# A change to a kernel

A Trainium2 kernel in raw Bass. Each change is traced through the code before it is run; then its result is given, and at the end why.

## The inputs

From the reference program:

~~~python
kernel_name = 'mk_macaron_d4_jaxref_r8_8a83c4'
~~~

The reference program's inputs, by name, type and shape:

~~~text
L0_attn_x: float32 [8, 512, 128]
L0_attn_Wqkv: float32 [384, 128]
L0_attn_bqkv: float32 [384]
L0_attn_Wr: float32 [257, 8]
L0_attn_br: float32 [257]
L0_ffn_gate_w: float32 [8, 128]
L0_ffn_experts_gate_up: float32 [8, 352, 128]
L0_ffn_experts_down: float32 [8, 128, 176]
L0_ffn_shared_gate_w: float32 [352, 128]
L0_ffn_shared_up_w: float32 [352, 128]
L0_ffn_shared_down_w: float32 [128, 352]
L0_ffn_shared_expert_gate_w: float32 [1, 128]
L1_attn_Wq: float32 [128, 128]
L1_attn_Wk: float32 [128, 128]
L1_attn_Wv: float32 [128, 1024]
L1_attn_Wo: float32 [1024, 128]
L1_ffn_in_proj_w: float32 [384, 128]
L1_ffn_in_proj_b: float32 [384]
L1_ffn_out_w: float32 [128, 128]
L1_ffn_out_b: float32 [128]
L1_ffn_ln1_g: float32 [128]
L1_ffn_ln1_b: float32 [128]
L1_ffn_router_w: float32 [8, 128]
L1_ffn_router_b: float32 [8]
L1_ffn_w1: float32 [8, 128, 128]
L1_ffn_b1: float32 [8, 128]
L1_ffn_w2: float32 [8, 128, 128]
L1_ffn_b2: float32 [8, 128]
L1_ffn_ln2_g: float32 [128]
L1_ffn_ln2_b: float32 [128]
L2_attn_Wq: float32 [128, 128]
L2_attn_Wv: float32 [128, 128]
L2_attn_Wc: float32 [128, 128]
L2_attn_Wp1: float32 [128, 128]
L2_attn_Wp2: float32 [128, 128]
L2_attn_identity: float32 [128]
L2_ffn_router_w: float32 [8, 128]
L2_ffn_expert_fc: float32 [8, 128, 512]
L2_ffn_expert_proj: float32 [8, 128, 512]
L3_attn_Wq: float32 [16, 8, 128]
L3_attn_bq: float32 [16, 8]
L3_attn_Wk: float32 [16, 8, 128]
L3_attn_bk: float32 [16, 8]
L3_attn_Wv: float32 [16, 8, 128]
L3_attn_bv: float32 [16, 8]
L3_attn_Wo: float32 [128, 128]
L3_attn_bo: float32 [128]
L3_ffn_router_w: float32 [64, 128]
L3_ffn_w_gate: float32 [64, 128, 96]
L3_ffn_w_up: float32 [64, 128, 96]
L3_ffn_w_down: float32 [64, 96, 128]
L3_ffn_ws_gate_up: float32 [128, 192]
L3_ffn_ws_down: float32 [96, 128]
~~~

## The kernel

This version passes the check below. Parts that the changes do not touch are left out, as marked.

~~~python
import numpy as np
import concourse.bass as bass
from concourse import mybir
from contextlib import ExitStack
F32 = mybir.dt.float32
BF16 = mybir.dt.bfloat16
U32 = mybir.dt.uint32
I32 = mybir.dt.int32
ALU = mybir.AluOpType
ACT = mybir.ActivationFunctionType
AX = mybir.AxisListType
NB, T, D = 8, 512, 128
N = NB * T
# ... lines 14 to 16 left out
class PoolDmaCount:
    def __init__(self, sem, base):
        self.sem, self.base = sem, base
    def wait(self, eng, n):
        eng.wait_ge(self.sem, self.base + n)
# ... lines 22 to 30 left out
    def sb(self, name, shape, dt=F32):
        return self.ctx.enter_context(self.nc.sbuf_tensor(f"{self.name}_{name}", shape, dt))
    def ps(self, name, shape=(128, 512), dt=F32):
        return self.ctx.enter_context(self.nc.psum_tensor(f"{self.name}_{name}", list(shape), dt))
    def sem(self, name):
        s = self.ctx.enter_context(self.nc.semaphore(f"{self.name}_{name}"))
        self.sems.append(s)
        return s
# ... lines 39 to 58 left out
def load_tiles(eng, dst, dram, b, permuted, sem):
    v = token_rows(dram, permuted)
    for k in range(TILES):
        src = v[bass.ds(b * TILES + k, 1)]
# ... lines 63 to 66 left out
def store_tiles(eng, dram, src, b, permuted, sem):
    v = token_rows(dram, permuted)
    for k in range(TILES):
        dst = v[bass.ds(b * TILES + k, 1)]
# ... lines 71 to 76 left out
def prep(nc, name, W, src, xnt, xn=None, permuted=False, affine=None, route=None, eps=1e-5):
    with Stage(nc, name) as st:
# ... lines 79 to 86 left out
        ident = st.sb("ident", [128, 128])
        psY = [st.ps(f"psY{i}") for i in range(2)]
# ... lines 89 to 120 left out
        y_done = st.sem("y_done")
# ... lines 122 to 128 left out
        paced = st.sem("paced")
# ... lines 130 to 139 left out
        with nc.Block() as block:
            @block.sync
            def _(sp):
                sp.dma_start(ident[:], W["ident"]).then_inc(const_in, 16)
# ... lines 144 to 150 left out
                with sp.Fori(0, NB // 2) as i:
# ... lines 152 to 156 left out
            def _(pool):
                pool.memset(half[:], -0.5).then_inc(half_set, 1)
                pool.wait_ge(half_set, 1)
                with pool.Fori(0, NB // 2) as i:
                    for s in range(2):
# ... lines 162 to 164 left out
                        if xn is not None:
                            pool.wait_ge(y_done, b + 1)
# ... lines 167 to 170 left out
                if xn is not None:
                    for s in range(2):
                        y_stored[s].wait(pool, NB // 2 * 64)
            @block.vector
            def _(v):
                v.sem_inc(x_free, 2)
                v.wait_ge(const_in, 16 * NCONST)
                with v.Fori(0, NB // 2) as i:
                    STEPS = [0]
                    PER = 2 * (3 + (2 if affine else 0)) + (2 * route["steps"] if route else 0)
                    def link(ins):
# ... lines 182 to 184 left out
                        v.sem_inc(paced, 1)
                    for s in range(2):
# ... lines 187 to 194 left out
                        v.tensor_scalar(vare[:, s], mv[:, s, :, 1], eps, None, ALU.add).then_inc(var_done, 1)
                        v.wait_ge(rstd_done, b + 1)
                        if not affine:
                            v.wait_ge(yT_ready, b + 1)
                            if xn is not None:
                                y_stored[s].wait(v, i * 64)
# ... lines 201 to 205 left out
                        if affine:
# ... lines 207 to 210 left out
                            if xn is not None:
                                y_stored[s].wait(v, i * 64)
                            link(v.tensor_tensor(z[:, s], y[:, s], o, ALU.add))
                        v.sem_inc(y_done, 1)
# ... lines 215 to 218 left out
                        link(v.tensor_tensor(lg[:], L, rb[:].unsqueeze(1).to_broadcast([128, TILES, R]), ALU.add))
# ... lines 220 to 224 left out
                        link(v.tensor_reduce(sm[:], ex[:], AX.X, ALU.add))
# ... lines 226 to 234 left out
                        if kind == "top2":
                            v.tensor_tensor(m0[:], iota[:], bc(fi[:, :, 0], E), ALU.is_equal)
                            link(v.tensor_tensor(m1[:], iota[:], bc(fi[:, :, 1], E), ALU.is_equal))
                            link(v.tensor_tensor(m0[:], m0[:], m1[:], ALU.add))
                            v.tensor_tensor(gt[:, :, 0:E], m0[:], pr[:], ALU.mult)
                            link(v.tensor_scalar(sg[:], sg[:], 1.0, None, ALU.add))
# ... lines 241 to 259 left out
            def _(pe):
# ... lines 261 to 264 left out
                with pe.Fori(0, NB // 2) as i:
                    for s in range(2):
                        b = i * 2 + s
                        out = z if affine else y
                        pe.wait_ge(y_done, b + 1)
                        pe.wait_ge(yT_copied, b + 1)
                        for k in range(TILES):
                            ins = pe.transpose(psY[s][:, k * 128:(k + 1) * 128], out[:, s, k], ident[:])
                        ins.then_inc(yT_ready, 1)
                        if route:
# ... lines 275 to 282 left out
                            for k in range(TILES):
                                ins = pe.transpose(psG[s][0:G * R, k * 128:(k + 1) * 128], parts[:, s, k], ident[:])
                            ins.then_inc(gates_turned, 1)
            @block.scalar
            def _(a):
# ... lines 288 to 294 left out
                with a.Fori(0, NB // 2) as i:
                    for s in range(2):
# ... lines 297 to 301 left out
                        a.copy(yT[:, s], psY[s][:]).then_inc(yT_copied, 1)
                        a.wait_ge(yT_copied, b + 3)
                        a.dma_start(xnt[:, bass.ds(b * T, T)], yT[:, s]).then_inc(yT_stored[s], 16)
                        if route:
# ... lines 306 to 314 left out
                            a.dma_start(route["table"][0:G * R, bass.ds(b * T, T)], gT[:, s]).then_inc(gates_stored[s], 16)
# ... lines 316 to 324 left out
def moe(nc, name, W, kind, X, xnt, table, hn=None, permuted=False):
# ... lines 326 to 330 left out
    with Stage(nc, name) as st:
# ... lines 332 to 368 left out
        up_done = st.sem("up_done")
        act_done = st.sem("act_done")
        mid_done = st.sem("mid_done")
        down_done = st.sem("down_done")
# ... lines 373 to 377 left out
        paced = st.sem("paced")
# ... lines 379 to 383 left out
        with nc.Block() as block:
            @block.sync
            def _(sp):
# ... lines 387 to 396 left out
                with sp.Fori(0, NB // 2) as i:
                    for s in range(2):
                        b = i * 2 + s
                        sp.wait_ge(in_free, b + 1)
                        sp.dma_start(xT[:, s], xnt[:, bass.ds(b * T, T)]).then_inc(x_in[s], 16)
                        sp.dma_start(g32[:, s], table[0:GR, bass.ds(b * T, T)]).then_inc(x_in[s], 16)
# ... lines 403 to 407 left out
            def _(pool):
# ... lines 409 to 412 left out
                with pool.Fori(0, NB // 2) as i:
# ... lines 414 to 420 left out
                for s in range(2):
                    stored[s].wait(pool, 64 * (NB // 2))
            @block.tensor
            def _(pe):
                pe.sem_inc(in_free, 2)
                pe.sem_inc(down_done, 2)
                pe.wait_ge(const_in, 16 * NCON[kind])
                pe.wait_ge(sel_cast, 1)
                with pe.Fori(0, NB // 2) as i:
                    for s in range(2):
# ... lines 431 to 436 left out
                        def up(c):
                            m = rows[c]
                            if kind == "L2":
# ... lines 440 to 445 left out
                                pe.matmul(psG[c % 2][:], w1[:, c * 128:(c + 1) * 128], xm[:, c // 4 % 2],
                                          start=True, stop=True).then_inc(up_done, 1)
# ... lines 448 to 452 left out
                            rep(c, m).then_inc(up_done, 1)
                        def down(c):
# ... lines 455 to 462 left out
                            ins.then_inc(down_done, 1)
# ... lines 464 to 474 left out
            def _(a):
                with a.Fori(0, NB // 2) as i:
                    for s in range(2):
                        b = i * 2 + s
                        for c in range(C):
                            m = rows[c]
                            a.wait_ge(up_done, b * C + c + 1)
# ... lines 482 to 492 left out
            def _(v):
# ... lines 494 to 498 left out
                with v.Fori(0, NB // 2) as i:
                    STEPS = [0]
                    PER = 2 * {"L0": C, "L1": 6, "L2": 0}[kind]
                    def link(ins):
# ... lines 503 to 505 left out
                        v.sem_inc(paced, 1)
                    for s in range(2):
# ... lines 508 to 511 left out
                        for c in range(C):
                            m = rows[c]
                            if kind == "L2" and c % 4 == 0:
                                e = c // 4
                                v.wait_ge(rep_done, b * 8 + e + 1)
                                if e >= 2:
                                    v.wait_ge(up_done, b * C + 4 * (e - 1))
# ... lines 519 to 522 left out
                            v.wait_ge(down_done, b * C + c + 1)
# ... lines 524 to 532 left out
                        stored[s].wait(v, i * 64)
                        O = psO[s][:].rearrange("p (k d) -> p k d", k=TILES)
                        if kind != "L1":
                            v.scalar_tensor_tensor(out=xo[:, s], in0=O, scalar=0.5, in1=xt[:, s],
                                                   op0=ALU.mult, op1=ALU.add).then_inc(out_done, 1)
                        else:
                            link(v.tensor_tensor(y2[:], O, hx[:, s], ALU.add))
# ... lines 540 to 545 left out
                            v.tensor_scalar(vare[:], mv[:, :, 1], 1e-5, None, ALU.add).then_inc(var_done, 1)
# ... lines 547 to 552 left out
                            link(v.tensor_tensor(y2[:], y2[:], gb[:, 1:2, :].to_broadcast([128, TILES, D]), ALU.add))
                            v.scalar_tensor_tensor(out=xo[:, s], in0=y2[:], scalar=0.5, in1=xt[:, s],
                                                   op0=ALU.mult, op1=ALU.add).then_inc(out_done, 1)
# ... lines 556 to 559 left out
def attention(nc, name, W, kind, xnt, S, X, out):
    key = {"rel": "A0", "block": "A1", "causal": "A2", "plain": "A3"}[kind]
    DV = 64 if kind == "causal" else HD
    VW = HEADS * DV
# ... lines 564 to 566 left out
    added = kind != "plain"
# ... lines 568 to 572 left out
    with Stage(nc, name) as st:
        ident = st.sb("ident", [128, 128])
# ... lines 575 to 578 left out
        wv = st.sb("wv", [128, VW])
# ... lines 580 to 598 left out
        psT = [st.ps(f"psT{i}") for i in range(2)]
        psO = [st.ps("psO", [128, 512 * OB])] if wide else [st.ps(f"psO{i}") for i in range(2)]
        if added:
# ... lines 602 to 629 left out
        turned = st.sem("turned")
# ... lines 631 to 643 left out
        paced = st.sem("paced")
# ... lines 645 to 652 left out
        with nc.Block() as block:
            @block.sync
            def _(sp):
                def const(dst, src):
                    sp.dma_start(dst, src).then_inc(const_in, 16)
                const(ident[:], W["ident"])
# ... lines 659 to 662 left out
                const(wv[:], W[f"{key}_wv"])
# ... lines 664 to 675 left out
                with sp.Fori(0, NB // 2) as i:
                    for s in range(2):
                        b = i * 2 + s
                        sp.wait_ge(in_free, b + 1)
                        sp.dma_start(xT[:, s], xnt[:, bass.ds(b * T, T)]).then_inc(x_in[s], 16)
                        sp.wait_ge(res_free, b + 1)
                        load_tiles(sp, xt[:, s], X, b, False, res_in[s])
                        if kind == "rel":
                            for u in range(U):
# ... lines 685 to 690 left out
                                row = S["PR"][bass.ds(b * U + u, 1)]
# ... lines 692 to 694 left out
            def _(pool):
# ... lines 696 to 700 left out
                with pool.Fori(0, NB // 2) as i:
# ... lines 702 to 705 left out
                for s in range(2):
                    stored[s].wait(pool, 64 * (NB // 2))
            @block.tensor
            def _(pe):
                pe.sem_inc(in_free, 2)
                pe.wait_ge(const_in, 16 * NCN)
                with pe.Fori(0, NB // 2) as i:
                    for s in range(2):
                        b = i * 2 + s
                        pe.wait_ge(x_in[s], i * 16 + 16)
                        for j in range(QK + NV):
# ... lines 717 to 730 left out
                            else:
# ... lines 732 to 734 left out
                                ins = pe.matmul(psP[j % 2][:, 0:w], xT[:, s, k * 128:(k + 1) * 128],
                                                wv[:, c * 512:c * 512 + w], start=True, stop=True)
# ... lines 737 to 741 left out
                        def scores(u):
                            it, h = divmod(u, PERT)
                            if u >= 2:
                                if added:
# ... lines 746 to 766 left out
                        def turn(u):
# ... lines 768 to 771 left out
                            for j in range(width(it) // 128):
                                ins = pe.transpose(psT[u % 2][:, j * 128:(j + 1) * 128],
                                                   p[:, u % 3, j * 128:(j + 1) * 128], ident[:])
                            ins.then_inc(turned, 1)
# ... lines 776 to 800 left out
                        def turn_values(it):
# ... lines 802 to 804 left out
                            for m in range(4):
                                ins = pe.transpose(psP[1][:, m * 128:(m + 1) * 128], oU[:, it % 2, m * 128:(m + 1) * 128],
                                                   ident[:])
                            ins.then_inc(tile_turned, 1)
                        def turn_output(it):
                            n = b * TILES + it
                            pe.wait_ge(tile_scaled, n + 1 + 1)
                            for c in range(OT):
# ... lines 813 to 816 left out
                                ins = pe.transpose(psP[c // 4][:, c % 4 * 128:(c % 4 + 1) * 128],
                                                   o[:, it % 2, c * 128:(c + 1) * 128], ident[:])
# ... lines 819 to 840 left out
            def _(a):
                a.wait_ge(const_in, 16 * NCN)
                a.wait_ge(queries_zero, 1)
                with a.Fori(0, NB // 2) as i:
                    for s in range(2):
# ... lines 846 to 860 left out
                        for u in range(U):
                            it, h = divmod(u, PERT)
                            a.wait_ge(max_done, b * U + u + 1)
                            if u >= 3:
                                a.wait_ge(turned, b * U + u - 2)
                            src = t[:, u % 3] if added else psS[u % 2][:]
# ... lines 867 to 877 left out
            def _(v):
# ... lines 879 to 887 left out
                with v.Fori(0, NB // 2) as i:
# ... lines 889 to 894 left out
                    for s in range(2):
                        b = i * 2 + s
                        for j in (1, 3, 4, 5, 6, 7):
                            v.wait_ge(proj_done, b * (QK + NV) + j + 1)
                            m = j % 4
                            if j < 4:
                                for g in range(4):
                                    r = slice(32 * g, 32 * g + 32)
                                    ins = v.tensor_scalar(q[r, m, g], psP[1][r], bq[r, m:m + 1], None, ALU.add)
                                ins.then_inc(qk_copied, 1)
                            else:
                                v.tensor_scalar(k_[:, m], psP[j % 2][:], bk[:, m:m + 1], -(HD ** -0.5), ALU.add,
# ... lines 907 to 912 left out
                        if kind != "causal":
                            for n in range(NV):
                                j = QK + n
                                v.wait_ge(proj_done, b * (QK + NV) + j + 1)
                                v.tensor_tensor(va[:, n, :, 0:HD], psP[j % 2][:, 0:VW].rearrange("p (h d) -> p h d", h=HEADS),
                                                bv[:].rearrange("p (h d) -> p h d", h=HEADS), ALU.add).then_inc(v_copied, 1)
                        def lowest(u):
# ... lines 920 to 922 left out
                            if added and u >= 3:
# ... lines 924 to 928 left out
                            elif block_kind:
                                link(v.tensor_tensor(t[:, u % 3], psS[u % 2][:], mask[:], ALU.add))
# ... lines 931 to 933 left out
                            else:
# ... lines 935 to 939 left out
                                v.sem_inc(paced, 1)
                                v.tensor_tensor_reduce(out=t[:, u % 3, 0:L], in0=psS[u % 2][:, 0:L], in1=plus, scale=1.0,
                                                       scalar=3e38, op0=ALU.add, op1=ALU.min,
# ... lines 943 to 945 left out
                        def copy_turned(u):
                            it, h = divmod(u, PERT)
                            v.wait_ge(turned, b * U + u + 1)
                            v.tensor_copy(pT[:, u % 2, 0:width(it)], psT[u % 2][:, 0:width(it)]).then_inc(turned_copied, 1)
# ... lines 950 to 953 left out
                        def scale_tile(it):
# ... lines 955 to 964 left out
                            if kind == "rel":
                                v.wait_ge(res_in[s], i * 64 + 64)
                                stored[s].wait(v, i * 64)
                                v.wait_ge(tile_scaled, n + 1 + 1)
                                v.tensor_tensor(xo[:, s, it], o[:, it % 2], xt[:, s, it], ALU.add).then_inc(out_done, 1)
# ... lines 970 to 976 left out
                        def finish_tile(it):
# ... lines 978 to 980 left out
                            stored[s].wait(v, i * 64)
                            if kind == "causal":
                                v.tensor_tensor(xo[:, s, it], psP[0][:, 0:D], xt[:, s, it], ALU.add).then_inc(out_done, 1)
                            else:
                                link(v.tensor_tensor(xo[:, s, it], psP[0][:, 0:D], bo[:], ALU.add))
                                v.tensor_tensor(xo[:, s, it], xo[:, s, it], xt[:, s, it], ALU.add).then_inc(out_done, 1)
# ... lines 987 to 1005 left out
def polar(nc, name, W, PT):
    with Stage(nc, name) as st:
        ident = st.sb("ident", [128, 128])
# ... lines 1009 to 1036 left out
        with nc.Block() as block:
            @block.sync
            def _(sp):
                sp.dma_start(ident[:], W["ident"]).then_inc(const_in, 16)
# ... lines 1041 to 1055 left out
            def _(pe):
# ... lines 1057 to 1070 left out
                for first, count in ((0, GROW), (GROW, SETTLE)):
                    with pe.Fori(first, first + count) as i:
# ... lines 1073 to 1080 left out
            def _(v):
                v.wait_ge(const_in, 80)
                for m in range(2):
                    v.tensor_tensor(sq[:], w0[:, m, 0], w0[:, m, 0], ALU.mult).then_inc(dve, 1)
                    v.wait_ge(dve, 2 * m + 1)
                    v.tensor_reduce(rows[:, m:m + 1], sq[:], AX.X, ALU.add).then_inc(dve, 1)
# ... lines 1087 to 1091 left out
                v.tensor_scalar(aI[:, 0], ident[:], QUINTIC[0], None, ALU.mult).then_inc(dve, 1)
                v.tensor_scalar(aI[:, 1], ident[:], CUBIC[0], None, ALU.mult).then_inc(dve, 1)
                v.wait_ge(dve, 6)
                for ph, (first, count, (_, cb, cc)) in enumerate(((0, GROW, QUINTIC), (GROW, SETTLE, CUBIC))):
                    with v.Fori(first, first + count) as i:
# ... lines 1097 to 1100 left out
                        for m in range(2):
                            v.wait_ge(gram_copied, n + 1 + m)
                            v.scalar_tensor_tensor(out=c_[:, m], in0=a[:, m], scalar=cb, in1=aI[:, ph], op0=ALU.mult,
                                                   op1=ALU.add).then_inc(dve, 1)
                        for m in range(2):
                            v.wait_ge(square_ready, n + 1 + m)
                            v.wait_ge(dve, n + 6 + 1 + m)
                            v.scalar_tensor_tensor(out=b_[:, m], in0=psA[m][:, 1], scalar=cc, in1=c_[:, m], op0=ALU.mult,
                                                   op1=ALU.add).then_inc(poly_ready, 1)
# ... lines 1110 to 1112 left out
def scan_attention(nc, name, W, xnt, X, PT):
    LEVELS = 9
    size = [513] + [256 >> k for k in range(LEVELS)]
    with Stage(nc, name) as st:
        wq = st.sb("wq", [128, 128])
        wv = st.sb("wv", [128, 128])
# ... lines 1119 to 1137 left out
        psY = [st.ps(f"psY{i}") for i in range(2)]
        combines = []
        def add(left, right, out, m, need):
            nb = min(NB, max(1, T // m))
            for b0 in range(0, NB, nb):
                combines.append((left[:, b0:b0 + nb], right[:, b0:b0 + nb], out[:, b0:b0 + nb], nb, m, need))
        for k in range(LEVELS):
# ... lines 1145 to 1147 left out
            add(lev[k][:, :, 0:2 * m:2], lev[k][:, :, 1:2 * m:2], out, m, need)
        DOWN = len(combines)
        for k in range(LEVELS - 1, -1, -1):
# ... lines 1151 to 1156 left out
            add(res[:, :, l0:l0 + 2 * w * (m - 1) + 1:2 * w], lev[k][:, :, 2:2 * m + 1:2],
# ... lines 1158 to 1181 left out
        with nc.Block() as block:
            @block.sync
            def _(sp):
                sp.dma_start(wq[:], W["S_wq"]).then_inc(const_in, 16)
                sp.dma_start(wv[:], W["S_wv"]).then_inc(const_in, 16)
# ... lines 1187 to 1191 left out
                with sp.Fori(0, NB // 2) as i:
                    for s in range(2):
                        b = i * 2 + s
                        sp.wait_ge(in_free, b + 1)
                        sp.dma_start(xT[:, s], xnt[:, bass.ds(b * T, T)]).then_inc(x_in[s], 16)
                with sp.Fori(0, NB // 2) as i:
# ... lines 1198 to 1202 left out
            def _(pool):
                pool.memset(eps[:], 1e-8).then_inc(eps_set, 1)
                with pool.Fori(0, NB // 2) as i:
# ... lines 1206 to 1209 left out
                for s in range(2):
                    stored[s].wait(pool, 64 * (NB // 2))
            @block.tensor
            def _(pe):
# ... lines 1214 to 1217 left out
                with pe.Fori(0, NB // 2) as i:
                    for s in range(2):
# ... lines 1220 to 1224 left out
                        pe.matmul(psP[1][:], wv[:], xT[:, s], start=True, stop=True).then_inc(v_ready, 1)
# ... lines 1226 to 1251 left out
                with pe.Fori(0, NB // 2) as i:
                    for s in range(2):
# ... lines 1254 to 1256 left out
                        for k in range(TILES):
                            ins = pe.matmul(psY[s][:, k * D:(k + 1) * D], g[:, s, k * 128:(k + 1) * 128], wc[:],
# ... lines 1259 to 1261 left out
            def _(a):
                a.wait_ge(eps_set, 1)
                with a.Fori(0, NB) as b:
                    a.wait_ge(q_ready, b + 1)
                    a.copy(seq[:, bass.ds(b, 1), 1:513], psP[0][:].unsqueeze(1)).then_inc(q_copied, 1)
# ... lines 1267 to 1277 left out
            def _(v):
# ... lines 1279 to 1281 left out
                with v.Fori(0, NB) as b:
                    v.wait_ge(v_ready, b + 1)
                    v.tensor_copy(val[:, bass.ds(b, 1), :], psP[1][:].unsqueeze(1)).then_inc(v_copied, 1)
# ... lines 1285 to 1299 left out
                with v.Fori(0, NB // 2) as i:
                    for s in range(2):
                        b = i * 2 + s
                        v.tensor_tensor(g[:, s].unsqueeze(1), res[:, bass.ds(b, 1), 1:513], val[:, bass.ds(b, 1), :],
# ... lines 1304 to 1306 left out
                        stored[s].wait(v, i * 64)
                        v.tensor_tensor(xo[:, s], psY[s][:].rearrange("p (k d) -> p k d", k=TILES), xt[:, s],
                                        ALU.add).then_inc(out_done, 1)
                        v.wait_ge(out_done, b + 1)
                        v.sem_inc(out_free, 1)
EX, FX, CAP = 64, 96, 64
ROWX = D + EX
def route64(nc, name, W, xnt, XW, X, SLOT):
    with Stage(nc, name) as st:
        ident = st.sb("ident", [128, 128])
        wr = st.sb("wr", [128, EX])
        wsg = st.sb("wsg", [128, 2 * FX])
        wsd = st.sb("wsd", [FX, D])
        ramp = st.sb("ramp", [EX, N])
        slot_no = st.sb("slot_no", [EX, CAP])
# ... lines 1322 to 1324 left out
        lg = st.sb("lg", [128, TILES, EX])
        mx = st.sb("mx", [128, TILES])
        ex = st.sb("ex", [128, TILES, EX])
        sm = st.sb("sm", [128, TILES])
        ri = st.sb("ri", [128, TILES])
        pr = st.sb("pr", [128, TILES, EX])
        left = st.sb("left", [128, TILES, EX])
        v8 = st.sb("v8", [128, TILES, 8])
        mk = st.sb("mk", [128, 2, TILES, EX])
        wt = st.sb("wt", [128, 2, TILES, EX])
        sg = st.sb("sg", [FX, T])
        h = st.sb("h", [FX, T])
        order = [st.sb(f"order{j}", [EX, N]) for j in range(2)]
        top = st.sb("top", [EX, CAP])
        none = st.sb("none", [EX, CAP])
        tok = st.sb("tok", [EX, CAP])
        toki = st.sb("toki", [EX, CAP], I32)
# ... lines 1342 to 1364 left out
        paced = st.sem("paced")
        slots_done = st.sem("slots_done")
        slots_stored = st.sem("slots_stored")
        with nc.Block() as block:
            @block.sync
            def _(sp):
                for dst, src in ((ident, "ident"), (wr, "L3_router"), (wsg, "L3_wsg"), (wsd, "L3_wsd"), (ramp, "L3_ramp")):
                    sp.dma_start(dst[:], W[src]).then_inc(const_in, 16)
                sp.dma_start(slot_no[:], W["iota8"][0:EX, 0:CAP]).then_inc(const_in, 16)
                sp.dma_start(X[N:N + CAP], W["zero_rows"][:, 0:D]).then_inc(const_in, 16)
                sp.dma_start(XW[N:N + CAP], W["zero_rows"]).then_inc(const_in, 16)
                with sp.Fori(0, NB // 2) as i:
                    for s in range(2):
                        b = i * 2 + s
                        sp.wait_ge(in_free, b + 1)
                        sp.dma_start(xT[:, s], xnt[:, bass.ds(b * T, T)]).then_inc(x_in[s], 16)
# ... lines 1381 to 1386 left out
            def _(pool):
                wide = XW[0:N, D:ROWX].rearrange("(g p) c -> g p c", p=128)
                with pool.Fori(0, NB // 2) as i:
                    for s in range(2):
                        b = i * 2 + s
                        pool.wait_ge(chosen, b + 1)
                        for k in range(TILES):
                            pool.dma_start(wide[bass.ds(b * TILES + k, 1)].rearrange("o p c -> (o p) c"),
# ... lines 1395 to 1397 left out
                for s in range(2):
                    stored[s].wait(pool, 64 * (NB // 2))
                    w_stored[s].wait(pool, 64 * (NB // 2))
            @block.tensor
            def _(pe):
                pe.wait_ge(const_in, 128)
                with pe.Fori(0, NB // 2) as i:
                    for s in range(2):
# ... lines 1406 to 1408 left out
                        for k in range(TILES):
                            ins = pe.matmul(psL[:, k * EX:(k + 1) * EX], xT[:, s, k * 128:(k + 1) * 128], wr[:], start=True,
                                            stop=True)
                        ins.then_inc(logits_ready, 1)
                        pe.matmul(psG[0:FX], wsg[:, 0:FX], xT[:, s], start=True, stop=True)
                        pe.matmul(psU[0:FX], wsg[:, FX:2 * FX], xT[:, s], start=True, stop=True).then_inc(shared_ready, 1)
# ... lines 1415 to 1420 left out
                        pe.sem_inc(paced, 1)
                        for k in range(TILES):
                            ins = pe.transpose(psM[0:EX, k * 128:(k + 1) * 128], mk[:, s, k], ident[:])
                        ins.then_inc(choice_turned, 1)
            @block.scalar
            def _(a):
                with a.Fori(0, NB // 2) as i:
                    for s in range(2):
                        b = i * 2 + s
                        a.wait_ge(shifted, b + 1)
                        a.activation(ex[:], lg[:], ACT.Exp).then_inc(exps_done, 1)
                        a.wait_ge(shared_ready, b + 1)
                        a.activation(sg[:], psG[0:FX], ACT.Silu).then_inc(silu_done, 1)
            @block.vector
            def _(v):
                v.sem_inc(in_free, 2)
                v.sem_inc(out_done, 1)
                v.sem_inc(choice_turned, 1)
                v.wait_ge(const_in, 128)
                with v.Fori(0, NB // 2) as i:
                    STEPS = [0]
                    PER = 2 * 9
                    def link(ins):
                        STEPS[0] += 1
                        ins.then_inc(dve, 1)
                        v.wait_ge(dve, i * PER + STEPS[0])
                        v.sem_inc(paced, 1)
                    for s in range(2):
                        b = i * 2 + s
                        v.wait_ge(logits_ready, b + 1)
                        L = psL[:, 0:TILES * EX].rearrange("p (k e) -> p k e", k=TILES)
                        link(v.tensor_reduce(mx[:], L, AX.X, ALU.max))
                        v.tensor_tensor(lg[:], L, bc(mx[:], EX), ALU.subtract).then_inc(shifted, 1)
                        v.wait_ge(exps_done, b + 1)
                        link(v.tensor_reduce(sm[:], ex[:], AX.X, ALU.add))
                        link(v.reciprocal(ri[:], sm[:]))
                        link(v.tensor_tensor(pr[:], ex[:], bc(ri[:], EX), ALU.mult))
                        for k in range(TILES):
                            ins = v.max(v8[:, k], pr[:, k])
                        link(ins)
                        for k in range(TILES):
                            ins = v.match_replace(left[:, k], v8[:, k], pr[:, k], -1.0)
                        v.tensor_reduce(sm[:], v8[:], AX.X, ALU.add)
                        link(ins)
                        v.wait_ge(choice_turned, b + 1)
                        w_stored[s].wait(v, i * 64)
                        link(v.tensor_scalar(mk[:, s], left[:], 0.0, None, ALU.is_lt))
                        link(v.reciprocal(ri[:], sm[:]))
                        link(v.tensor_tensor(left[:], pr[:], mk[:, s], ALU.mult))
                        v.tensor_tensor(wt[:, s], left[:], bc(ri[:], EX), ALU.mult).then_inc(chosen, 1)
                        v.wait_ge(silu_done, b + 1)
                        v.tensor_tensor(h[:], sg[:], psU[0:FX], ALU.mult).then_inc(h_done, 1)
                        v.wait_ge(choice_turned, b + 1 + 1)
                        v.tensor_tensor(order[0][:, bass.ds(b * T, T)], psM[0:EX], ramp[:, bass.ds(b * T, T)],
                                        ALU.mult).then_inc(choice_kept, 1)
                        v.wait_ge(shared_out, b + 1)
                        v.wait_ge(res_in[s], i * 64 + 64)
                        stored[s].wait(v, i * 64)
                        v.scalar_tensor_tensor(out=xo[:, s], in0=psO[:].rearrange("p (k d) -> p k d", k=TILES), scalar=0.5,
                                               in1=xt[:, s], op0=ALU.mult, op1=ALU.add).then_inc(out_done, 1)
                        v.wait_ge(out_done, b + 1 + 1)
                        v.wait_ge(choice_kept, b + 1)
                        v.sem_inc(in_free, 1)
                assert STEPS[0] == PER, (STEPS[0], PER)
                done = PER * (NB // 2)
                for c in range(CAP // 8):
                    part = top[:, 8 * c:8 * c + 8]
                    v.max(part, order[c % 2][:]).then_inc(dve, 1)
                    v.wait_ge(dve, done + 2 * c + 1)
                    v.match_replace(order[1 - c % 2][:], part, order[c % 2][:], 0.0).then_inc(dve, 1)
                    v.wait_ge(dve, done + 2 * c + 2)
                done += 2 * (CAP // 8)
                v.tensor_scalar(none[:], top[:], 0.0, None, ALU.is_equal).then_inc(dve, 1)
                v.wait_ge(dve, done + 1)
                v.tensor_tensor(none[:], none[:], slot_no[:], ALU.mult).then_inc(dve, 1)
                v.wait_ge(dve, done + 2)
                v.tensor_tensor(tok[:], none[:], top[:], ALU.subtract).then_inc(dve, 1)
                v.wait_ge(dve, done + 3)
                v.tensor_scalar(toki[:], tok[:], float(N), None, ALU.add).then_inc(slots_done, 1)
def experts64(nc, name, W, XW, X, SLOT):
# ... lines 1501 to 1510 stand in the diff
        y = st.sb("y", [CAP, 4, D])
        psT = [st.ps(f"psT{s}") for s in range(2)]
        psH = [st.ps(f"psH{s}") for s in range(2)]
# ... lines 1514 to 1520 stand in the diff
        up_done = st.sem("up_done")
        silu_done = st.sem("silu_done")
        h_done = st.sem("h_done")
        down_done = st.sem("down_done")
        picked = st.sem("picked")
        y_done = st.sem("y_done")
        added = st.pool_dma_sem(16 * EX)
        paced = st.sem("paced")
        with nc.Block() as block:
            @block.sync
            def _(sp):
                sp.dma_start(ident[:], W["ident"]).then_inc(const_in, 16)
                with sp.Fori(0, EX // 4) as i:
                    for s in range(4):
# ... lines 1535 to 1567 stand in the diff
                pe.wait_ge(const_in, 16)
                with pe.Fori(0, EX // 4) as i:
                    for s in range(4):
                        e = i * 4 + s
# ... lines 1572 to 1584 stand in the diff
                    for s in range(4):
                        e = i * 4 + s
                        a.wait_ge(up_done, e + 1)
# ... lines 1588 to 1607 stand in the diff
RW = 511
def skewed(row, base, n):
    full = row.rearrange("o n -> (o n)")
    sub = full[base:base + 128 * (RW - 1)].rearrange("(p w) -> p w", w=RW - 1)
    return sub[:, 0:n]
def relative(nc, name, W, xnt, PR):
    U = TILES * HEADS
    with Stage(nc, name) as st:
        wq = st.sb("wq", [128, 4, 128])
        bq = st.sb("bq", [128, 4])
        wrel = st.sb("wrel", [128, 4, RW + 1])
        xT = st.sb("xT", [128, 2, T])
        q = st.sb("q", [128, 4, T])
        rp = st.sb("rp", [128, 4, RW])
        psP = [st.ps(f"psP{i}") for i in range(2)]
        psR = [st.ps(f"psR{i}") for i in range(4)]
        const_in = st.sem("const_in")
        x_in = [st.sem(f"x_in{s}") for s in range(2)]
        in_free = st.sem("in_free")
        proj_done = st.sem("proj_done")
        q_copied = st.sem("q_copied")
        rel_ready = st.sem("rel_ready")
        rel_copied = st.sem("rel_copied")
        rel_stored = [st.sem(f"rel_stored{j}") for j in range(4)]
        with nc.Block() as block:
            @block.sync
            def _(sp):
                sp.dma_start(wq[:].rearrange("p a b -> p (a b)"), W["A0_wq"]).then_inc(const_in, 16)
                sp.dma_start(bq[:], W["A0_bq"]).then_inc(const_in, 16)
                sp.dma_start(wrel[:], W["A0_wrel"].rearrange("p (g w) -> p g w", g=4)).then_inc(const_in, 16)
                with sp.Fori(0, NB // 2) as i:
                    for s in range(2):
                        b = i * 2 + s
                        sp.wait_ge(in_free, b + 1)
                        sp.dma_start(xT[:, s], xnt[:, bass.ds(b * T, T)]).then_inc(x_in[s], 16)
                        for u in range(U):
                            sp.wait_ge(rel_copied, b * U + u + 1 + 1)
                            dst = PR[bass.ds(b * U + u, 1), 0:128 * RW].rearrange("o (p w) -> (o p) w", w=RW)
                            sp.dma_start(dst, rp[:, u % 4]).then_inc(rel_stored[u % 4], 16)
                for j in range(4):
                    sp.wait_ge(rel_stored[j], NB * U // 4 * 16 + 16)
            @block.tensor
            def _(pe):
                pe.sem_inc(in_free, 2)
                pe.wait_ge(const_in, 48)
                with pe.Fori(0, NB // 2) as i:
                    for s in range(2):
                        b = i * 2 + s
                        pe.wait_ge(x_in[s], i * 16 + 16)
                        for m in range(4):
                            if m >= 2:
                                pe.wait_ge(q_copied, b * 4 + m - 1)
                            ins = pe.matmul(psP[m % 2][:], wq[:, m], xT[:, s], start=True, stop=True)
                            ins.then_inc(proj_done, 1)
                        pe.wait_ge(q_copied, b * 4 + 4)
                        pe.sem_inc(in_free, 1)
                        for u in range(U):
                            it, h = divmod(u, HEADS)
                            m, g = divmod(h, 4)
                            if u >= 4:
                                pe.wait_ge(rel_copied, b * U + u - 3 + 1)
                            else:
                                pe.wait_ge(rel_copied, b * U + 1)
                            pe.matmul(psR[u % 4][:], q[:, m, it * 128:(it + 1) * 128], wrel[:, g],
                                      start=True, stop=True).then_inc(rel_ready, 1)
            @block.vector
            def _(v):
                v.wait_ge(const_in, 48)
                with v.Fori(0, NB // 2) as i:
                    for s in range(2):
                        b = i * 2 + s
                        for m in range(4):
                            v.wait_ge(proj_done, b * 4 + m + 1)
                            v.tensor_scalar(q[:, m], psP[m % 2][:], bq[:, m:m + 1], None, ALU.add).then_inc(q_copied, 1)
            @block.scalar
            def _(a):
                a.sem_inc(rel_copied, 1)
                for j in range(4):
                    a.sem_inc(rel_stored[j], 16)
                with a.Fori(0, NB // 2) as i:
                    for s in range(2):
# ... lines 1689 to 1725 left out
def stage_L3_ffn(nc, W, X, S):
    prep(nc, "p7", W, X, S["XNT"], xn=S["XW"][0:N, 0:D])
    route64(nc, "r3", W, S["XNT"], S["XW"], S["Xfull"], S["SLOT"])
    experts64(nc, "e3", W, S["XW"], S["Xfull"], S["SLOT"])
# ... lines 1730 to 1749 left out
def program(nc, W, out, stages):
    full = nc.dram_tensor("X", [N + CAP, D], F32).ap()
    X = full[0:N]
    S = {
        "Xfull": full,
        "XW": nc.dram_tensor("XW", [N + CAP, ROWX], F32).ap(),
        "SLOT": nc.dram_tensor("SLOT", [EX, CAP], I32).ap(),
        "PT": nc.dram_tensor("PT", [2, 128, 128], F32).ap(),
        "XNT": nc.dram_tensor("XNT", [D, N], F32).ap(),
        "XN": nc.dram_tensor("XN", [N, D], F32).ap(),
        "H": nc.dram_tensor("H", [N, D], F32).ap(),
        "Y": nc.dram_tensor("Y", [N, D], F32).ap(),
        "PR": nc.dram_tensor("PR", [NB * TILES * HEADS, 128 * RW + 128], F32).ap(),
        "GT": nc.dram_tensor("GT", [27, N], F32).ap(),
# ... lines 1764 to 1772 left out
def layout(inputs):
# ... lines 1774 to 1776 left out
    w["ident"] = np.eye(128, dtype=f)
# ... lines 1778 to 1811 left out
    w["L3_ramp"] = np.broadcast_to(N - np.arange(N, dtype=f), (EX, N))
    w["L3_wgu"] = np.stack([I["L3_ffn_w_gate"], I["L3_ffn_w_up"]], 2).transpose(1, 0, 2, 3)
    w["L3_wd"] = I["L3_ffn_w_down"]
    w["zero_rows"] = np.zeros((CAP, ROWX), f)
# ... lines 1816 to 1865 left out
    arrays, W = {}, {}
    for name, a in layout(inputs).items():
        arrays[f"in_{name}_dram"] = a
        W[name] = nc.dram_tensor(f"in_{name}_dram", a.shape, mybir.dt.from_np(a.dtype), kind="ExternalInput").ap()
# ... lines 1870 to 1873 left out
~~~

## The check

Each version is built for the chip and then run in the instruction-level simulator with its race detector on. The run must end, and the outputs must be finite and agree with the reference within bounds. A version can fail by a data race, a semaphore race, a deadlock, NaN or inf, wrong values, a read of memory that it has not written, or a refusal by the build. The simulator fills memory that was never written with NaN and refuses most reads of bytes that still belong to an earlier tile.

## Change 1, to the kernel above

~~~diff
--- before.py
+++ after.py
@@ -1501,10 +1501,10 @@
     with Stage(nc, name) as st:
         ident = st.sb("ident", [128, 128])
         idx = st.sb("idx", [CAP, 4, 1], I32)
-        xg = st.sb("xg", [CAP, 2, ROWX])
+        xg = st.sb("xg", [CAP, 4, ROWX])
         xgT = st.sb("xgT", [128, 2, CAP])
-        wgu = st.sb("wgu", [128, 2, 2, FX])
-        wd = st.sb("wd", [FX, 2, D])
+        wgu = st.sb("wgu", [128, 4, 2, FX])
+        wd = st.sb("wd", [FX, 4, D])
         wv = st.sb("wv", [CAP, 2])
         sg = st.sb("sg", [FX, 2, CAP])
         h = st.sb("h", [FX, 2, CAP])
@@ -1514,7 +1514,7 @@
         psY = [st.ps(f"psY{s}") for s in range(2)]
         const_in = st.sem("const_in")
         idx_in = [st.sem(f"idx_in{s}") for s in range(4)]
-        w_in = [st.sem(f"w_in{s}") for s in range(2)]
+        w_in = [st.sem(f"w_in{s}") for s in range(4)]
         gathered = [st.pool_dma_sem(16 * EX // 2) for s in range(2)]
         turned = st.sem("turned")
         turned_copied = st.sem("turned_copied")
@@ -1535,33 +1535,35 @@
                         e = i * 4 + s
                         added.wait(sp, i * 64 + 16 * s)
                         sp.dma_start(idx[:, s], SLOT[bass.ds(e, 1)].rearrange("o c -> c o")).then_inc(idx_in[s], 16)
-                        if s >= 2:
-                            sp.wait_ge(down_done, e - 1 + 1)
-                        else:
-                            sp.wait_ge(down_done, i * 4 + 1)
-                        sp.dma_start(wgu[:, s % 2], W["L3_wgu"][:, bass.ds(e, 1)].rearrange("p o a f -> p (o a) f")).then_inc(w_in[s % 2], 16)
-                        sp.dma_start(wd[:, s % 2], W["L3_wd"][bass.ds(e, 1)].rearrange("o f d -> (o f) d")).then_inc(w_in[s % 2], 16)
+                        sp.wait_ge(down_done, e + 1)
+                        sp.dma_start(wgu[:, s], W["L3_wgu"][:, bass.ds(e, 1)].rearrange("p o a f -> p (o a) f")).then_inc(w_in[s], 16)
+                        sp.dma_start(wd[:, s], W["L3_wd"][bass.ds(e, 1)].rearrange("o f d -> (o f) d")).then_inc(w_in[s], 16)
             @block.gpsimd
             def _(pool):
-                with pool.Fori(0, EX // 4) as i:
+                def gather(k, n):
+                    pool.wait_ge(idx_in[k], n * 16 + 16)
+                    pool.wait_ge(turned, n * 4 + k + 1)
+                    pool.wait_ge(picked, n * 4 + k + 1)
+                    pool.sem_inc(paced, 1)
+                    pool.indirect_dma_start(out=xg[:, k], out_offset=None, in_=XW,
+                                            in_offset=bass.IndirectOffsetOnAxis(ap=idx[:, k], axis=0)
+                                            ).then_inc(gathered[k % 2].sem, 16)
+                def add(k, e):
+                    pool.wait_ge(y_done, e + 1)
+                    added.wait(pool, e * 16)
+                    pool.sem_inc(paced, 1)
+                    pool.indirect_dma_start(out=X, out_offset=bass.IndirectOffsetOnAxis(ap=idx[:, k], axis=0),
+                                            in_=y[:, k], in_offset=None, compute_op=ALU.add).then_inc(added.sem, 16)
+                gather(0, 0)
+                gather(1, 0)
+                with pool.Fori(0, EX // 4 - 1) as i:
                     for s in range(4):
-                        e = i * 4 + s
-                        pool.wait_ge(idx_in[s], i * 16 + 16)
-                        if s >= 2:
-                            pool.wait_ge(turned, e - 1 + 1)
-                            pool.wait_ge(picked, e - 1 + 1)
-                        else:
-                            pool.wait_ge(turned, i * 4 + 1)
-                            pool.wait_ge(picked, i * 4 + 1)
-                        pool.sem_inc(paced, 1)
-                        pool.indirect_dma_start(out=xg[:, s % 2], out_offset=None, in_=XW,
-                                                in_offset=bass.IndirectOffsetOnAxis(ap=idx[:, s], axis=0)
-                                                ).then_inc(gathered[s % 2].sem, 16)
-                        pool.wait_ge(y_done, e + 1)
-                        added.wait(pool, e * 16)
-                        pool.sem_inc(paced, 1)
-                        pool.indirect_dma_start(out=X, out_offset=bass.IndirectOffsetOnAxis(ap=idx[:, s], axis=0),
-                                                in_=y[:, s], in_offset=None, compute_op=ALU.add).then_inc(added.sem, 16)
+                        gather((s + 2) % 4, i + (s + 2) // 4)
+                        add(s, i * 4 + s)
+                for s in range(4):
+                    if s < 2:
+                        gather(s + 2, EX // 4 - 1)
+                    add(s, EX - 4 + s)
                 added.wait(pool, EX * 16)
             @block.tensor
             def _(pe):
@@ -1572,13 +1574,13 @@
                         q = s % 2
                         gathered[q].wait(pe, (i * 2 + s // 2) * 16 + 16)
                         pe.sem_inc(paced, 1)
-                        pe.transpose(psT[q][:, 0:CAP], xg[:, q, 0:D], ident[0:CAP, 0:CAP]).then_inc(turned, 1)
+                        pe.transpose(psT[q][:, 0:CAP], xg[:, s, 0:D], ident[0:CAP, 0:CAP]).then_inc(turned, 1)
                         pe.wait_ge(turned_copied, e + 1)
-                        pe.wait_ge(w_in[q], (i * 2 + s // 2) * 32 + 32)
-                        pe.matmul(psH[q][0:FX, 0:CAP], wgu[:, q, 0], xgT[:, q], start=True, stop=True)
-                        pe.matmul(psH[q][0:FX, CAP:2 * CAP], wgu[:, q, 1], xgT[:, q], start=True, stop=True).then_inc(up_done, 1)
+                        pe.wait_ge(w_in[s], i * 32 + 32)
+                        pe.matmul(psH[q][0:FX, 0:CAP], wgu[:, s, 0], xgT[:, q], start=True, stop=True)
+                        pe.matmul(psH[q][0:FX, CAP:2 * CAP], wgu[:, s, 1], xgT[:, q], start=True, stop=True).then_inc(up_done, 1)
                         pe.wait_ge(h_done, e + 1)
-                        pe.matmul(psY[q][0:CAP, 0:D], h[:, q], wd[:, q], start=True, stop=True).then_inc(down_done, 1)
+                        pe.matmul(psY[q][0:CAP, 0:D], h[:, q], wd[:, s], start=True, stop=True).then_inc(down_done, 1)
             @block.scalar
             def _(a):
                 with a.Fori(0, EX // 4) as i:
@@ -1588,20 +1590,20 @@
                         a.activation(sg[:, s % 2], psH[s % 2][0:FX, 0:CAP], ACT.Silu).then_inc(silu_done, 1)
             @block.vector
             def _(v):
-                v.sem_inc(down_done, 1)
-                v.sem_inc(turned, 1)
-                v.sem_inc(picked, 1)
+                v.sem_inc(down_done, 4)
+                v.sem_inc(turned, 4)
+                v.sem_inc(picked, 4)
                 with v.Fori(0, EX // 4) as i:
                     for s in range(4):
                         e = i * 4 + s
                         q = s % 2
-                        v.wait_ge(turned, e + 1 + 1)
+                        v.wait_ge(turned, e + 1 + 4)
                         v.tensor_copy(xgT[:, q], psT[q][:, 0:CAP]).then_inc(turned_copied, 1)
-                        v.tensor_copy(wv[:, q:q + 1], xg[:, q, bass.ds(e + D, 1)]).then_inc(picked, 1)
+                        v.tensor_copy(wv[:, q:q + 1], xg[:, s, bass.ds(e + D, 1)]).then_inc(picked, 1)
                         v.wait_ge(silu_done, e + 1)
                         v.tensor_tensor(h[:, q], sg[:, q], psH[q][0:FX, CAP:2 * CAP], ALU.mult).then_inc(h_done, 1)
-                        v.wait_ge(down_done, e + 1 + 1)
-                        v.wait_ge(picked, e + 1 + 1)
+                        v.wait_ge(down_done, e + 1 + 4)
+                        v.wait_ge(picked, e + 1 + 4)
                         added.wait(v, i * 64)
                         v.tensor_scalar(y[:, s], psY[q][0:CAP, 0:D], wv[:, q:q + 1], 0.5, ALU.mult,
                                         ALU.mult).then_inc(y_done, 1)
~~~

### Trace

1. The hunks, in order.
 - Buffers: `xg` goes from 2 to 4 slots, as do `wgu` and `wd`. `xgT`, `wv`, `sg`, `h` keep 2 slots; `y` and `idx` keep 4.
 - Semaphores: `w_in` goes from 2 to 4; `gathered` stays at 2, indexed `k % 2`.
 - sync: the weight loads move to slot `s`, `w_in[s]`, behind `down_done >= e + 1`. The `added.wait` and the `idx` load are context and stay.
 - gpsimd: split into `gather(k, n)` and `add(k, e)`. Two gathers run ahead of the loop, then each trip issues a gather two experts ahead of the add, with a tail for the last four experts.
 - tensor: reads `xg[:, s]`, `wgu[:, s]`, `wd[:, s]`, and waits `w_in[s] >= i * 32 + 32`.
 - vector: initial counts of `down_done`, `turned`, `picked` become 4; the waits become `e + 1 + 4`; `wv` is picked from `xg[:, s]`.

2. Space. ROWX = 128 + 64 = 192, so an `xg` slot is 768 B per partition and two more are 1536 B. A `wgu` slot is 2·96·4 = 768 B, two more 1536 B. A `wd` slot is 512 B, two more 1024 B. The growth is 4096 B per partition. The stage's other tiles are of the same few-hundred-byte order, far under the usable size. PSUM is not touched.

3. Credit counts for reused slots. Is `xg[:, k]` free when gather(k, n) overwrites it? The last readers are the transpose and the pick of expert (n-1)·4 + k. With 4 initial counts, `turned` after that transpose is 4 + (n-1)·4 + k + 1 = n·4 + k + 1, exactly the wait in `gather`; `picked` counts alike. For n = 0, k = 0..3 the waits ask 1..4 and the initial 4 satisfies them. For n = 15, k = 3 the wait is 64, reached after expert 59's transpose, the previous user of slot 3. The counts are right.

4. Weight slots. `sp.wait_ge(down_done, e + 1)` with 4 initial counts means expert e - 4 has finished its down matmul, the last reader of `wd[:, s]`, which follows the up matmuls that read `wgu[:, s]`. Each `w_in[s]` receives 32 per trip from two loads, and PE asks i·32 + 32, which only the full count of both can reach. The next pair on that semaphore is behind the down matmul, hence behind PE's wait. This closes.

5. Vector waits. `turned >= e + 5` is met after e + 1 transposes over 4 credits, and likewise `down_done` and `picked`. For e = 63 they ask 68 = 64 + 4. Consistent.

6. Coverage of the pool schedule. EX // 4 = 16, so the loop runs i = 0..14. At trip i, s = 0 it gathers (2, i), s = 1 gathers (3, i), s = 2 gathers (0, i + 1), s = 3 gathers (1, i + 1). The tail gathers (2, 15) and (3, 15) and adds 60..63. Every expert is gathered once and added once, in order.

7. Does each hoisted gather have its index in time? The producer is the sync queue, whose printed lines are:
 `added.wait(sp, i * 64 + 16 * s)`
 `sp.dma_start(idx[:, s], ...).then_inc(idx_in[s], 16)`
 Run by hand, i = 0:
 - s = 0: the wait asks base + 0, passes; `idx[:, 0]` is loaded; `down_done >= 1` passes on the credits; the weights load.
 - s = 1: the wait asks base + 16. That is one completed add, since `add` increments `added.sem` by 16.
 - s = 2: base + 32, two completed adds.

 The pool queue begins:
 - gather(0, 0): `idx_in[0] >= 16`, met; `turned >= 1` and `picked >= 1`, met; issued.
 - gather(1, 0): `pool.wait_ge(idx_in[1], 16)`. That needs the `idx[:, 1]` load, which sync issues only after `added >= base + 16`.
 - add(0, 0) stands after gather(1, 0) and after gather(2, 0) in the same queue.

 So gather(1, 0) waits for an index load, the load waits for add 0, and add 0 is behind gather(1, 0).

8. Could anything else raise `added` and open the cycle? `PoolDmaCount.wait` adds a base to n; the stage that sets the base is left out. The printed uses fix its meaning. `add(k, e)` waits for `e * 16`, meaning e earlier adds, and the end waits for `EX * 16` after EX adds of 16, matching `st.pool_dma_sem(16 * EX)`. So n counts completed adds from zero in this stage. The vector and tensor bodies printed do not increment `added.sem`. In the removed code gather(1) stood after add 0, so sync's wait for base + 16 was satisfiable; the hoist took that order away and the sync wait was not moved with it.

9. Could the wait be passed in another order of sync instructions? The sync body is one in-order stream with no branch around the wait, and at i = 0, s = 1 it meets `added.wait` before any other source of `idx_in[1]`. `idx_in[s]` is a separate semaphore per slot, so the first load cannot stand in for it. The other engines are no help: PE and vector can take expert 0 as far as `y_done = 1`, then PE stops at `gathered[1]`, and vector stops at `turned >= 6`. All four queues are stuck.

10. Were the opening past it, the same cycle returns: at loop i = 0, s = 0, gather(2, 0) needs `idx_in[2]`, hence base + 32, with no add issued. Later, gather(0, 1) at s = 2 needs `added >= base + 64` while adds 2 and 3 are still behind it.

11. The two `gathered` semaphores. gather(0, 0) and gather(2, 0) would both increment `gathered[0]`, and the credits would let the second issue before PE has seen the first. The Trainium skill's DMA page says that two DMAs in flight on one semaphore can let a wait for the first pass on increments of the second. That would be a semaphore race at PE's wait for 16. However, gather(2, 0) is never issued, since the queue is stopped one gather earlier.

12. Operands: the indirect DMAs keep their forms with a different slot; the transpose and matmuls keep their shapes, with `xg[:, s, 0:D]` in [64, 128] and `wgu[:, s, 0]` in [128, 96]. Nothing new is illegal there.

13. Weighing. The shared `gathered` count is a possible fault that lies behind a certain one. The cycle of gather(1, 0), the `idx[:, 1]` load and add 0 forms on every schedule within the first expert. The forecast is that the run stops with pool waiting on `idx_in[1]` and sync waiting on `added`.

Verdict before the run: it deadlocks (chance of passing: 3 in 100).

### Result

The version deadlocked.

~~~text
DeadlockException: Deadlock detected!
simulate(): machine quiescent with 7 timeline(s) still parked — deadlock:
  Core 0: SP waits for PL, PL waits for SP.
  The program has branches, so an instruction said to be still to come may never run.
  Core 0: SP is stuck at I-38279 (FusedRegOps, just before kernel.py:1537): pool_dma2 (Sem102) is 272 and must be >= 288. PL I-30949 (DMACopy, kernel.py:1555) would add 16, but comes 15 instructions after I-30913, where PL is stuck; 19 more instructions would add to it.
  Core 0: PL is stuck at I-30913 (EventSemaphore, just before kernel.py:1548): e3_28_idx_in1 (Sem245) is 0 and must be >= 16. SP I-30844 (DMACopy, kernel.py:1537) would add 16, but comes 1 instruction after I-38279, where SP is stuck.
  Core 0: PE is stuck at I-31090 (EventSemaphore, just before kernel.py:1577): pool_dma1 (Sem101) is 4368 and must be >= 4384. PL I-30917 (DMACopy, kernel.py:1548) would add 16, but comes 3 instructions after I-30913, where PL is stuck; 19 more instructions would add to it.
  Core 0: DVE is stuck at I-31195 (TensorCopy, kernel.py:1601): e3_28_turned (Sem153) is 5 and must be >= 6. PE I-31074 (Matmult, kernel.py:1577) adds 1 on each pass of its loop, and PE is stuck in that loop at I-31090; 3 more instructions would add to it.
  Core 0: ACT is stuck at I-31146 (Activation, kernel.py:1590): e3_28_up_done (Sem155) is 1 and must be >= 2. PE I-31086 (Matmult, kernel.py:1581) adds 1 on each pass of its loop, and PE is stuck in that loop at I-31090; 3 more instructions would add to it.
~~~

## Trying a fix

Step 7 found the cycle: SP waits at `pool_dma2` 272 for 288, PL at `idx_in1` 0 for 16. Slot reuse needs only adds through expert e - 4, a count 48 lower. The cycle hid step 11's shared `gathered` count; gather e must also follow expert e - 2's transpose, at `turned` e + 3.

~~~diff
--- before.py
+++ after.py
@@ -1534,5 +1534,5 @@
                     for s in range(4):
                         e = i * 4 + s
-                        added.wait(sp, i * 64 + 16 * s)
+                        sp.wait_ge(added.sem, i * 64 + (added.base - 48 + 16 * s))
                         sp.dma_start(idx[:, s], SLOT[bass.ds(e, 1)].rearrange("o c -> c o")).then_inc(idx_in[s], 16)
                         sp.wait_ge(down_done, e + 1)
@@ -1543,5 +1543,5 @@
                 def gather(k, n):
                     pool.wait_ge(idx_in[k], n * 16 + 16)
-                    pool.wait_ge(turned, n * 4 + k + 1)
+                    pool.wait_ge(turned, n * 4 + k + 3)
                     pool.wait_ge(picked, n * 4 + k + 1)
                     pool.sem_inc(paced, 1)
~~~

With base 272 the first index waits ask 224 to 272 and pass. Later, gather e + 2 needs e - 1 adds, all issued ahead of it. The `turned` wait puts each gather behind PE's wait on the same count; its last value is 66 of 68, and add e needs that transpose anyway. Four slots and two-ahead gathers stay. The risk is the left-out definition of `base`, likely a plain integer, and some unseen ordering fault. Chance of passing: 86 in 100.

The patched version passed the check.

The run confirms both edits together; neither was tested alone, and the patched version was not run on a chip. It cures the cycle and keeps the slots and early gathers, capped at two gathers not yet transposed by the `turned` wait that the two `gathered` counts need. "The cycle hid" is false: the old index wait ordered `gathered`, and loosening it exposed that count. Gathers 0 and 1 have no expert e - 2, and the credits meet their `turned` waits. The integer `base` was a guess.

## Why change 1 failed

An index slot is free once the add that last used it has completed, so the load for expert e need only wait for adds up to e - 4. This follows from the code. Before the change, add e stood between gathers e and e + 2 and also ordered their shared count; in the patched version the `turned` wait does. A chip would hang too (not run): the Trainium skill's page on hangs lists unsatisfiable semaphore waits as a cause.

The trace in hindsight. The forecast was right, and step 7 decided it.

Step 11 is false in "the credits would let the second issue before PE has seen the first". In the failing version `gather(2, 0)` also waits for `idx_in[2]`, whose load needs two completed adds. Add 0 follows `y_done` 1, which follows PE's wait on `gathered[0]`. Step 13's "possible fault" therefore does not exist there; it arises only once the index wait is loosened, and the patched version orders that count with `n * 4 + k + 3`.

Step 9's "All four queues are stuck" omits ACT, which the message shows waiting for `up_done` 2. Step 2's "of the same few-hundred-byte order" is wrong for `y`, which takes 4 · 128 · 4 = 2048 B per partition; this had no part in the result.

The message and the passing run agree with step 8's reading of the left-out base as a plain offset.

To carry over. When a gather is hoisted above an add on one in-order queue, follow each semaphore it waits on to its producer on the other queue, and check that this producer does not itself wait for the add now behind the gather. If that producer's wait is then loosened, recheck which other shared counts it was ordering.
